# A change to a kernel

A Trainium2 kernel in raw Bass. Each change is traced through the code before it is run; then its result is given, and at the end why.

## The inputs

From the reference program:

~~~python
kernel_name = 'mk_seq_postln_d2_jaxref_r8_803dc7'
~~~

The reference program's inputs, by name, type and shape:

~~~text
L0_attn_x: float32 [4, 1024, 128]
L0_attn_W_Q: float32 [16, 64, 128]
L0_attn_W_K: float32 [16, 64, 128]
L0_attn_W_V: float32 [16, 64, 128]
L0_attn_W_O: float32 [16, 128, 64]
L0_ffn_Wq: float32 [128, 2560]
L0_ffn_Wkv: float32 [128, 5120]
L0_ffn_Ws: float32 [128, 40]
L0_ffn_Wd: float32 [128, 40]
L0_ffn_Wo: float32 [64, 640]
L1_attn_Wq: float32 [128, 1024]
L1_attn_Wk: float32 [128, 1024]
L1_attn_Wv: float32 [128, 1024]
L1_attn_Wo: float32 [1024, 128]
L1_attn_rel_bias: float32 [32, 16]
L1_ffn_Wg: float32 [128, 16]
L1_ffn_bg: float32 [16]
L1_ffn_w1: float32 [16, 128, 128]
L1_ffn_b1: float32 [16, 1]
L1_ffn_w2: float32 [16, 128, 128]
L1_ffn_b2: float32 [16, 1]
L1_ffn_w3: float32 [16, 128, 128]
L1_ffn_b3: float32 [16, 1]
~~~

## The kernel

This version passes the check below. Parts that the changes do not touch are left out, as marked.

~~~python
from contextlib import ExitStack
import numpy as np
import concourse.bass as bass
from concourse import mybir
F32 = mybir.dt.float32
F32R = mybir.dt.float32r
U32 = mybir.dt.uint32
ALU = mybir.AluOpType
ACT = mybir.ActivationFunctionType
X = mybir.AxisListType.X
ds = bass.ds
B, T, D = 4, 1024, 128
P = 128
NB = T // P
DH = 64
CH = 512
# ... lines 17 to 19 left out
E0, TOP = 5, 3
GW = E0 * DH
NBUCKET, MAXDIST = 32, 128
NE, TOPK = 16, 32
PR = 4
# ... lines 25 to 28 left out
NPAIR = 8
GP = B * NPAIR
STRIP = T + P
TAB_NEAR = T + 2 * P
TAB = TAB_NEAR + CH
LN = 6
# ... lines 35 to 41 stand in the diff
        self.units = [(c, j) for c in range(2) for j in range(4 * c + 4 if causal else NB)]
        self.U = len(self.units)
        self.at1 = 4 if causal else NB
        self.mx = [(i, c) for i in range(NB) for c in range(2) if not causal or 4 * c <= i]
        self.NMX = len(self.mx)
        self.mt_unit = 14
        self.mx_blocks = [2] * (self.U // 2)
        self.lead = sum(self.mx_blocks[self.U // 2 - (1 if causal else 2):])
        self.sums = 11 if causal else 14
        self.near_units = [u for u, (c, j) in enumerate(self.units) if self.near(c, j)]
    def lo(self, c, j):
        return max(0, j * P - c * CH) if self.causal else 0
    def near(self, c, j):
        lo, hi = max(j - 1, 4 * c), min(j + 2, 4 * c + 4)
# ... lines 56 to 85 left out
        after = p == 0 and b > 0
# ... lines 87 to 133 left out
def pair_stage(nc, cst, st, w, x_in, x_out, cut=None, bias=None):
    with ExitStack() as ctx:
# ... lines 136 to 140 left out
        def sem(name):
            used.append(cst.semaphore(f"{st.name}_{name}"))
            return used[-1]
        U, NMX, NZ = st.U, st.NMX, 9
        ah = sb("ah", [P, 3, T], F32R)
        al = sb("al", [P, 3, T], F32R)
        bh = sb("bh", [P, 3, T], F32R)
        bl = sb("bl", [P, 3, T], F32R)
# ... lines 149 to 170 left out
        misc = ps("misc", [P, CH])
        x_in_sem = [sem(f"x_in{n}") for n in range(2)]
        xT_full, xh_done, xl_done = sem("xT_full"), sem("xh_done"), sem("xl_done")
        ab_full, hi_done, lo_done = sem("ab_full"), sem("hi_done"), sem("lo_done")
# ... lines 175 to 203 left out
        def half(c):
            return slice(c * CH, (c + 1) * CH)
# ... lines 206 to 222 left out
        def _(pe):
            mm = nc.tensor.matmul
            before = None
            def misc_free():
# ... lines 227 to 237 left out
                elif kind == "xt":
                    pe.wait_ge(xl_done, 2 * of + k + 1)
# ... lines 240 to 243 left out
            def misc_job(job):
# ... lines 245 to 255 left out
                if job[0] == "mt":
# ... lines 257 to 260 left out
                    nc.tensor.transpose(misc[:, 0:P], m8[:, g % 2, :, :].rearrange("p a n -> p (a n)"),
                                        cst.ident[:, :]).then_inc(mt_full, 1)
                    return
                kind, of, k = job
                if kind == "item":
                    b, p = divmod(of, NPAIR)
                    if p == 0 and k == 0:
                        pe.wait_ge(xh_done, 2 * b + 2)
                        pe.wait_ge(xl_done, 2 * b + 2)
                    side, c, cols = 2 * (k // 2), k % 2, slice(p * P, (p + 1) * P)
# ... lines 271 to 274 left out
                elif kind == "v":
                    cols = slice((of % NPAIR) * P, (of % NPAIR + 1) * P)
# ... lines 277 to 303 left out
            def maxima(g, n):
                i, c = st.mx[n]
                if n == 0:
                    pe.wait_ge(hi_done, 4 * g + 4)
                pe.wait_ge(mx_read, NMX * g + n)
                hi = min(CH, (i + 1) * P - c * CH) if st.causal else CH
# ... lines 310 to 313 left out
            def scores(k):
# ... lines 315 to 320 left out
                lo, keys, r = st.lo(c, j), slice(j * P, (j + 1) * P), g % 3
                cols = slice(c * CH + lo, (c + 1) * CH)
# ... lines 323 to 332 left out
            def values(k):
# ... lines 334 to 345 left out
                lo, end = st.lo(c, j), u + 1 == U or u + 1 == st.at1
# ... lines 347 to 389 left out
        def _(act):
            def copy(out, src):
                return nc.scalar.activation(out, src, ACT.Copy)
            def misc_job(job):
# ... lines 394 to 403 left out
                if kind == "item":
# ... lines 405 to 407 left out
                    dst = ah if k < 2 else bh
# ... lines 409 to 427 left out
            def exponentials(k):
                g, u = divmod(k, U)
                c, j = st.units[u]
                if st.near(c, j):
                    at = g * len(st.near_units) + st.near_units.index(u)
# ... lines 433 to 438 left out
                lo = st.lo(c, j)
# ... lines 440 to 449 left out
            def copy_values(s):
# ... lines 451 to 454 left out
                copy(z[:, g % NZ, half(c)], pv[:, :]).then_inc(pv_read, 1)
# ... lines 456 to 465 left out
            for g, u, k, first, second in blocks():
# ... lines 467 to 476 left out
                for t in of_kind(first + second, ("cut",)):
                    act.wait_ge(raw_in, 16 * 6 * (t[1] + 1))
                    act.wait_ge(cut_out, 32 * t[1])
                    copy(side_hi[:, :], raw[:, :]).then_inc(cut_hi, 1)
# ... lines 481 to 485 left out
        def _(dve):
            tt, f32 = nc.vector.tensor_tensor, lambda a: a.bitcast(F32)
            def misc_job(job):
# ... lines 489 to 494 left out
                if kind == "item":
                    hi, lo = (ah, al) if k < 2 else (bh, bl)
                    cols = half(k % 2)
                    dve.wait_ge(hi_done, 4 * of + k + 1)
                    if of >= 3:
                        dve.wait_ge(st_full, (of - 2) * U)
                    tt(lo[:, of % 3, cols], misc[:, :], f32(hi[:, of % 3, cols]), ALU.subtract)\
                        .then_inc(lo_done, 1)
                elif kind == "xt":
# ... lines 504 to 507 left out
                    tt(xl[:, half(k)], misc[:, :], f32(xh[:, half(k)]), ALU.subtract).then_inc(xl_done, 1)
                else:
                    dve.wait_ge(t_full, 2 * of + k + 1)
                    x = x2[:, of % 2, 4 * k:4 * k + 4, :]
                    tt(x, x, misc[:, :].rearrange("p (i d) -> p i d", d=D), ALU.add).then_inc(res_done, 1)
            def maxima(g, n):
                i, c = st.mx[n]
                dve.wait_ge(mx_full, NMX * g + n + 1)
                if not st.biased:
                    nblk = min(4, i + 1 - 4 * c)
                    if 4 * c <= i < 4 * c + 4:
                        at = slice(i * P - c * CH, i * P - c * CH + P)
                        tt(mx[:, :, at], mx[:, :, at],
                           cst.mask.unsqueeze(1).to_broadcast([P, 2, P]), ALU.add).then_inc(m_mask, 1)
# ... lines 522 to 552 left out
            def max_rows(g):
                dve.wait_ge(mt_full, g + 1)
                if g >= 2:
                    dve.wait_ge(st_full, (g - 1) * U)
                for c in range(2):
                    tt(mr[:, g % 2, half(c)].rearrange("p (i n) -> p i n", n=P),
                       misc[:, 0:P].unsqueeze(1).to_broadcast([P, 4, P]),
                       cst.negp[:, 4 * c:4 * c + 4].unsqueeze(2).to_broadcast([P, 4, P]), ALU.mult)\
                        .then_inc(rows_done, 1)
            def near_biases(k):
# ... lines 563 to 567 left out
                lo, hi = st.near(c, j)
                s = sT[:, k % 2, :, (lo - 4 * c) * P:(hi - 4 * c) * P]
                at = (lo - (j - 1)) * P
                tt(s, s, near[:, g % 2, :, at:at + (hi - lo) * P], ALU.add).then_inc(bias_done, 1)
            def reciprocals(s, n):
                dve.wait_ge(rs_read, s + 1)
                cols = recip[:, s % 2, n * P:(n + 1) * P]
                nc.vector.reciprocal(cols, cols).then_inc(recip_done, 1)
            def layer_norm(b, n):
# ... lines 577 to 583 left out
                if n == 0:
                    ins = nc.vector.tensor_reduce(mean, x, X, ALU.add)
                elif n == 1:
                    ins = nc.vector.tensor_scalar(mean, mean, 1.0 / D, None, ALU.mult)
                elif n == 2:
                    ins = tt(x, x, wide(mean), ALU.subtract)
                elif n == 3:
                    dve.wait_ge(t_full, 2 * b + 2)
                    ins = tt(square, x, x, ALU.mult)
                elif n == 4:
                    ins = nc.vector.tensor_reduce(var, square, X, ALU.add)
                elif n == 5:
                    nc.vector.tensor_scalar(var, var, 1.0 / D, EPS, ALU.mult, ALU.add).then_inc(var_done, 1)
                    return
                else:
                    dve.wait_ge(rstd_done, b + 1)
                    ins = tt(x, x, wide(rstd[:, :]), ALU.mult)
                ins.then_inc(ln_step, 1)
# ... lines 602 to 621 left out
            for g, u, k, first, second in blocks():
# ... lines 623 to 638 left out
                for t in first + second:
# ... lines 640 to 643 left out
                    elif t[0] == "cut":
                        dve.wait_ge(cut_hi, t[1] + 1)
                        tt(side_lo[:, :], raw[:, :], f32(side_hi[:, :]), ALU.subtract).then_inc(cut_lo, 1)
# ... lines 647 to 656 left out
        def _(pool):
            def add(k):
                g, u = divmod(k, U)
                c, j = st.units[u]
                s, lo, p = 2 * g + c, st.lo(c, j), prob[:, k % PR, :, :]
# ... lines 662 to 665 left out
                if st.causal and j >= 4 * c:
                    pool.sem_inc(cst.copy_begun, 1)
                    nc.gpsimd.affine_select(out=p[:, :, lo:lo + P], in_=p[:, :, lo:lo + P],
                                            pattern=[[0, 2], [1, P]], base=0, channel_multiplier=-1,
                                            compare_op=ALU.is_ge, fill=0.0).then_inc(diag_done, 1)
# ... lines 671 to 684 left out
            def normalize(s):
# ... lines 686 to 688 left out
                nc.gpsimd.tensor_tensor(out, out, recip[:, s % 2, :], ALU.mult).then_inc(z_done, 1)
# ... lines 690 to 704 left out
        def _(sp):
# ... lines 706 to 731 left out
            def raw_weights(h):
                if h > 0:
                    sp.wait_ge(cut_lo, h)
                for at, q_at, first, end, q_first, q_end in ((0, 3 * P, 0, 3, 0, 2),
                                                             (CH, CH + 2 * P, 3, 5, 2, 5)):
                    kv = raw[:, at:at + (end - first) * P].rearrange("p (e a d) -> p e a d", a=2, d=DH)
                    cols = slice(h * GW + first * DH, h * GW + end * DH)
# ... lines 739 to 741 left out
                    cols = slice(h * GW + q_first * DH, h * GW + q_end * DH)
# ... lines 743 to 746 left out
            for g in range(GP):
# ... lines 748 to 756 left out
                if st.causal and g % 3 == 2 and g // 3 < HF:
                    for side, at, done in ((0, side_hi, cut_hi), (1, side_lo, cut_lo)):
                        sp.wait_ge(done, g // 3 + 1)
                        sp.dma_start(cut["dram"][g // 3, side, :, :], at[:, :].bitcast(F32)).then_inc(cut_out, 16)
            store(B - 1)
            sp.wait_ge(x_stored, 16 * B)
            if st.causal:
                sp.wait_ge(cut_out, 32 * HF)
        return used
# ... lines 766 to 773 stand in the diff
        b, p = divmod(g, self.NP)
        out = [[] for _ in range(self.U)]
        if g + 2 < self.GP:
            n = 0
            for u, count in enumerate(self.pj_steps):
                out[u] += [("pj", g + 2, n + k) for k in range(count)]
                n += count
        if g + 1 < self.GP:
            n = 0
            for u, count in enumerate(self.mx_steps):
                out[u] += [("mx", g + 1, n + k) for k in range(count)]
                n += count
            out[self.mt_unit].append(("mt", g + 1))
        if g + 1 < self.GP:
            for k in range(4):
                out[k].append(("item", g + 1, k))
# ... lines 790 to 823 stand in the diff
GMISC = ("item", "rs", "zt", "gt", "y", "t", "gx", "gl")
def gated_stage(nc, cst, st, w, x_in, x_out):
    with ExitStack() as ctx:
        used = []
# ... lines 828 to 831 left out
        def sem(name):
            used.append(cst.semaphore(f"{st.name}_{name}"))
            return used[-1]
        U, NMX, NP, GP = st.U, st.NMX, st.NP, st.GP
        NGATE, NW = 2 * HF * E0, 3 * GW
        ah = sb("ah", [P, 2, T], F32R)
        al = sb("al", [P, 2, T], F32R)
        bh = sb("bh", [P, 2, T], F32R)
        bl = sb("bl", [P, 2, T], F32R)
# ... lines 841 to 844 left out
        qkv = sb("qkv", [P, 3, NB, 3, P])
# ... lines 846 to 859 left out
        part = sb("part", [P, RINGP, 10 * DH])
# ... lines 861 to 873 left out
        misc = ps("misc", [P, CH])
# ... lines 875 to 877 left out
        top_step, top_done = sem("top_step"), sem("top_done")
        xh_done, xl_done = sem("xh_done"), sem("xl_done")
        px_full, py_full = sem("px_full"), sem("py_full")
        p_dve, p_act, p_done = sem("p_dve"), sem("p_act"), sem("p_done")
        ab_full, hi_done, lo_done = sem("ab_full"), sem("hi_done"), sem("lo_done")
# ... lines 883 to 890 left out
        gt_full, gT_done = sem("gt_full"), sem("gT_done")
        y_full, yT_done, t_full, res_done = sem("y_full"), sem("yT_done"), sem("t_full"), sem("res_done")
        ln_step, var_done, rstd_done = sem("ln_step"), sem("var_done"), sem("rstd_done")
        x_stored, set_up = sem("x_stored"), sem("set_up")
# ... lines 895 to 900 stand in the diff
            return slice(hd * DH, (hd + 1) * DH)
        def half(c):
            return slice(c * CH, (c + 1) * CH)
        def units():
            for g in range(GP):
                for u, (c, j) in enumerate(st.units):
                    yield g, u, g * U + u, c, j, schedule[g][u]
        def tail_pass(k):
            u = k % U
            if u == 2 and k > 2:
                return 2 * (k // U) - 1
            return 2 * (k // U) if u == st.at1 + 2 else None
        def summed(g, i):
            first = lambda pairs: 2 * NB * pairs - NB * -(-pairs // NP)
# ... lines 915 to 920 left out
        def step(g, n):
            return 2 * NB * g + n, n // NB, n % NB
# ... lines 923 to 928 left out
        def _(pe):
            mm = nc.tensor.matmul
            before = banks = borrowed = None
            def banks_free(bank):
# ... lines 933 to 935 left out
                if kind == "pj":
                    pe.wait_ge(p_act if bank else p_dve, E0 * (2 * NB * of + n + 1))
# ... lines 938 to 961 left out
            def misc_job(job):
                nonlocal before
                misc_free()
                before = job
                if job[0] == "rs":
                    s = job[1]
                    pe.wait_ge(sum_done, st.summed(st.last_of_pass(s) - 1))
                    for hd in range(2):
                        for n in range(4):
                            at = 4 * hd + n
                            last = mm(misc[:, at:at + 1], psum_p[:, s % 2, hd, n * P:(n + 1) * P],
                                      cst.ones[:, 0:1], start=True, stop=True)
                    last.then_inc(rs_full, 1)
# ... lines 975 to 984 stand in the diff
                        pe.wait_ge(x_in_sem[of % 3], 16 * (of // 3 + 1))
                    for n in range(4):
                        last = nc.tensor.transpose(misc[:, n * P:(n + 1) * P], x3[:, of % 3, 4 * k + n, :],
                                                   cst.ident[:, :])
                    last.then_inc(gx_full, 1)
                elif kind == "gl":
                    if of == 0 and k == 0:
                        pe.wait_ge(const_in, 16 * (2 + E0))
                    pe.wait_ge(xT_done, 2 * of + k + 1)
                    for n in range(4):
                        i = 4 * k + n
                        last = mm(misc[:, n * NGATE:(n + 1) * NGATE], xT[:, i * P:(i + 1) * P], wgate[:, :],
                                  start=True, stop=True)
                    last.then_inc(gl_full, 1)
                elif kind == "zt":
                    pe.wait_ge(pv_read, 2 * of + k + 1)
                    for n in range(4):
                        at = (4 * k + n) * P
# ... lines 1003 to 1005 left out
                elif kind == "gt":
                    pe.wait_ge(gsum_done, summed(NP * of + NP - 1, k))
# ... lines 1008 to 1012 left out
                elif kind == "y":
                    pe.wait_ge(gT_done, NB * of + 4 * k + 4)
                    for n in range(3):
                        rows = P if n < 2 else DH
                        last = mm(misc[:, :], wo_r[0:rows, n, :], gT[0:rows, n, :], start=n == 0, stop=n == 2)
                    last.then_inc(y_full, 1)
                else:
                    pe.wait_ge(yT_done, 2 * of + k + 1)
                    for n in range(4):
                        i = 4 * k + n
                        last = nc.tensor.transpose(misc[:, n * P:(n + 1) * P], yT[:, i * P:(i + 1) * P],
                                                   cst.ident[:, :])
                    last.then_inc(t_full, 1)
# ... lines 1026 to 1033 stand in the diff
                rows = slice(i * P, (i + 1) * P)
                for bank, cols, full in ((1, slice(CH, NW), py_full), (0, slice(0, CH), px_full)):
                    if other is not None:
                        pe.wait_ge(exp_done, other)
                    elif g >= 2:
                        banks_free(bank)
                    elif m >= 3:
                        pe.wait_ge(p_act if bank else p_dve, E0 * (m - 2))
                    o = step_bank(g, n, other)[:, bank, 0:cols.stop - cols.start]
                    mm(o, xh[:, rows], wr[:, hd, 0, cols], start=True, stop=False)
                    mm(o, xl[:, rows], wr[:, hd, 0, cols], start=False, stop=False)
                    mm(o, xh[:, rows], wr[:, hd, 1, cols], start=False, stop=True).then_inc(full, 1)
# ... lines 1046 to 1049 left out
            def maxima(g, n, other=None):
                nonlocal banks, borrowed
                i, c = st.mx[n]
                if n == 0:
                    pe.wait_ge(hi_done, 4 * g + 4)
# ... lines 1055 to 1067 left out
                else:
                    pe.wait_ge(p_dve, 2 * E0 * 2 * NB)
                    pe.wait_ge(p_act, 2 * E0 * 2 * NB)
# ... lines 1071 to 1075 left out
            def m_transpose(g):
                nonlocal banks
                pe.wait_ge(m_step, g + 1)
                banks = ("mt", g, 0)
                nc.tensor.transpose(mx[:, 0, 0:P], m8[:, g % 2, :, :].rearrange("p a n -> p (a n)"),
                                    cst.ident[:, :]).then_inc(mt_full, 1)
            def scores(g, u, k, c, j):
# ... lines 1083 to 1085 left out
                if borrowed is not None:
                    kind, of, n = borrowed
                    if kind == "pj":
                        pe.wait_ge(p_dve, E0 * (2 * NB * of + n + 1))
                        pe.wait_ge(p_act, E0 * (2 * NB * of + n + 1))
# ... lines 1091 to 1128 left out
            m_transpose(0)
            for g, u, k, c, j, todo in units():
                scores(g, u, k, c, j)
                steps = [t for t in todo if t[0] == "pj"]
                chunks = [t for t in todo if t[0] == "mx"]
# ... lines 1134 to 1139 stand in the diff
                    if t[0] in GMISC:
                        misc_job(t)
                if k >= 2:
# ... lines 1143 to 1150 stand in the diff
                if t[0] in GMISC:
                    misc_job(t)
        @block.scalar
        def _(act):
            def copy(out, src):
                return nc.scalar.activation(out, src, ACT.Copy)
            def misc_job(job):
                if job[0] == "rs":
                    return
                kind, of, k = job
                if kind == "item":
# ... lines 1162 to 1169 stand in the diff
                        act.wait_ge(xl_done, 2 * of)
                        act.wait_ge(gl_full, 2 * of)
                    copy(xT[:, half(k)], misc[:, :]).then_inc(xT_done, 1)
                elif kind == "gl":
                    act.wait_ge(gl_full, 2 * of + k + 1)
                    if of >= 2:
                        act.wait_ge(p_dve, E0 * 2 * NB * NP * (of - 1))
                    at = 4 * k * 2 * HF
                    nc.scalar.activation(
                        gate[:, of % 2, :, at:at + 8 * HF].rearrange("p e (i n) -> p i n e", i=4),
                        misc[:, 0:4 * NGATE].rearrange("p (i n e) -> p i n e", i=4, e=E0),
                        ACT.Sigmoid).then_inc(sig_done, 1)
                elif kind == "zt":
# ... lines 1183 to 1185 left out
                    copy(ztok[:, k, :, :, :].rearrange("p n a d -> p (n a d)"), misc[:, :])\
                        .then_inc(ztok_done, 1)
                elif kind == "gt":
# ... lines 1189 to 1192 left out
                    copy(gT[:, :, (k % 4) * P:(k % 4 + 1) * P],
                         misc[:, 0:3 * P].rearrange("p (k n) -> p k n", k=3)).then_inc(gT_done, 1)
                elif kind == "y":
                    act.wait_ge(y_full, 2 * of + k + 1)
                    if of > 0:
                        act.wait_ge(t_full, 2 * of)
                    copy(yT[:, half(k)], misc[:, :]).then_inc(yT_done, 1)
# ... lines 1200 to 1206 stand in the diff
                h, b = 2 * (g % NP) + hd, g // NP
                at = i * 2 * HF + h
                scale = lambda s, e: gate[:, b % 2, e, at + s * HF:at + s * HF + 1]
                if n == 0:
                    act.wait_ge(top_done, b + 1)
                if m >= RINGP:
                    act.wait_ge(p_done, 2 * (m - RINGP + 1))
                act.wait_ge(py_full, m + 1)
                bank = step_bank(g, n, other)
                out = part[:, m % RINGP, :]
# ... lines 1217 to 1230 left out
            def copy_values(s):
# ... lines 1232 to 1235 left out
                copy(z[:, half(c)], pv[:, :]).then_inc(pv_read, 1)
# ... lines 1237 to 1247 left out
            for g, u, k, c, j, todo in units():
# ... lines 1249 to 1254 left out
                for t in todo:
                    if t[0] in GMISC:
                        misc_job(t)
                    elif t[0] == "xs":
                        x_hi(t[1], t[2])
            copy_values(2 * GP - 1)
            for t in ending:
# ... lines 1262 to 1264 left out
        def _(dve):
            tt, f32 = nc.vector.tensor_tensor, lambda a: a.bitcast(F32)
            def misc_job(job):
                if job[0] == "rs":
                    row_shares(job[1])
                if job[0] not in ("item", "t"):
# ... lines 1271 to 1278 stand in the diff
                    tt(lo[:, of % 2, cols], misc[:, :], f32(hi[:, of % 2, cols]), ALU.subtract)\
                        .then_inc(lo_done, 1)
                else:
                    dve.wait_ge(t_full, 2 * of + k + 1)
                    x = x3[:, of % 3, 4 * k:4 * k + 4, :]
                    tt(x, x, misc[:, :].rearrange("p (i d) -> p i d", d=D), ALU.add).then_inc(res_done, 1)
            def row_shares(s):
                g, c = divmod(s, 2)
                b, h = g // NP, 2 * (g % NP)
                dve.wait_ge(rs_full, s + 1)
                nc.vector.reciprocal(recip[:, s % 2, :, :],
                                     misc[:, 0:8].rearrange("p (a i) -> p a i", a=2)).then_inc(rs_read, 1)
# ... lines 1291 to 1298 left out
            def masked(g, i):
# ... lines 1300 to 1304 left out
                tt(prod[:, i % 2, :, :, :],
                   ztok[:, i // 4, i % 4, :, :].unsqueeze(1).to_broadcast([P, E0, 2, DH]),
                   share[:, g % 2, :, i, :].unsqueeze(3).to_broadcast([P, E0, 2, DH]),
                   ALU.mult).then_inc(prod_done, 1)
            def project(g, n, other=None):
                m, hd, i = step(g, n)
                h, b = 2 * (g % NP) + hd, g // NP
                at = i * 2 * HF + h
# ... lines 1313 to 1315 left out
                if m >= RINGP:
                    dve.wait_ge(p_done, 2 * (m - RINGP + 1))
                dve.wait_ge(px_full, m + 1)
                bank = step_bank(g, n, other)
                out, more, n = part[:, m % RINGP, 0:3 * DH], part[:, m % RINGP, 3 * DH:6 * DH], 0
                for to, col, width, count, s in ((slice(DH, 3 * DH), 0, P, 3, 0), (slice(0, DH), 3 * P, DH, 2, 1)):
                    o = out[:, to]
                    for e in range(count):
                        src = bank[:, 0, col + e * width:col + (e + 1) * width]
                        if e == 0:
                            dve.wait_ge(p_act, E0 * m + s + 1)
                        else:
                            dve.wait_ge(p_dve, E0 * m + n)
                        nc.vector.scalar_tensor_tensor(o, src, scale(s, e), o if e else more[:, to],
                                                       ALU.mult, ALU.add).then_inc(p_dve, 1)
                        n += 1
# ... lines 1332 to 1364 stand in the diff
                i, c = st.mx[n]
                dve.wait_ge(mx_full, NMX * g + n + 1)
                bank = triple(n) if g == 0 else mx[:, :, :] if other is None else sT[:, (other + 1) % 2, :, :]
                nc.vector.tensor_reduce(bm[:, g % 2, :, i, c], bank, X, ALU.max).then_inc(mx_read, 1)
# ... lines 1369 to 1374 left out
            def max_rows(g):
                dve.wait_ge(mt_full, g + 1)
                if g >= 2:
                    dve.wait_ge(st_full, (g - 1) * U)
                for c in range(2):
                    tt(mr[:, g % 2, half(c)].rearrange("p (i n) -> p i n", n=P),
                       mx[:, 0, 0:P].unsqueeze(1).to_broadcast([P, 4, P]),
                       cst.negp[:, 4 * c:4 * c + 4].unsqueeze(2).to_broadcast([P, 4, P]), ALU.mult)\
                        .then_inc(rows_done, 1)
            def layer_norm(b, n):
# ... lines 1385 to 1392 left out
                if n == 0:
                    ins = nc.vector.tensor_reduce(mean, x, X, ALU.add)
                elif n == 1:
                    ins = nc.vector.tensor_scalar(mean, mean, 1.0 / D, None, ALU.mult)
                elif n == 2:
                    ins = tt(x, x, wide(mean), ALU.subtract)
                elif n == 3:
                    ins = tt(squared, x, x, ALU.mult)
                elif n == 4:
                    ins = nc.vector.tensor_reduce(var, squared, X, ALU.add)
                elif n == 5:
                    nc.vector.tensor_scalar(var, var, 1.0 / D, EPS, ALU.mult, ALU.add).then_inc(var_done, 1)
                    return
                else:
                    dve.wait_ge(rstd_done, b + 1)
                    ins = tt(x, x, wide(rstd[:, :]), ALU.mult)
                ins.then_inc(ln_step, 1)
# ... lines 1410 to 1425 left out
            max_rows(0)
            late = []
            for g, u, k, c, j, todo in units():
                for t in late:
                    misc_job(t)
                steps = [t for t in todo if t[0] == "pj"]
                chunks = [t for t in todo if t[0] == "mx"]
# ... lines 1433 to 1438 stand in the diff
                    if t[0] == "mx":
                        if t not in early:
# ... lines 1441 to 1448 stand in the diff
                        masked(t[1], t[2])
                    elif t[0] == "xs":
                        x_lo(t[1], t[2])
                    elif t[0] == "top":
                        top_experts(t[1], t[2])
                late = [t for t in todo if t[0] in GMISC]
            for t in ending:
                if t[0] == "zp":
# ... lines 1457 to 1462 left out
        def _(pool):
            def add(k):
# ... lines 1465 to 1478 left out
                nc.gpsimd.tensor_tensor(out, src, p, ALU.add).then_inc(sum_done, 1)
            def combine(g, n):
                m, hd, i = step(g, n)
                acc, two, q4 = (part[:, m % RINGP, at * DH:to * DH] for at, to in ((0, 3), (6, 9), (9, 10)))
                pool.wait_ge(p_act, E0 * (m + 1))
                nc.gpsimd.tensor_tensor(two[:, 0:DH], two[:, 0:DH], q4, ALU.add).then_inc(p_done, 1)
                pool.wait_ge(p_dve, E0 * (m + 1))
                if g >= 3:
                    pool.wait_ge(pv_done, (g - 3) * U + NB + i + 1)
                pool.wait_ge(p_done, 2 * m + 1)
                split = lambda a: a.rearrange("p (a d) -> p a d", a=3)
                nc.gpsimd.tensor_tensor(qkv[:, g % 3, i, :, heads(hd)], split(acc), split(two), ALU.add)\
                    .then_inc(p_done, 1)
            def gather(g, i):
                p, out = prod[:, i % 2, :, :, :], gsum[:, i, :, :]
                pool.wait_ge(prod_done, NB * g + i + 1)
                if g % NP == 0:
                    if g > 0:
                        pool.wait_ge(gt_full, NB * (g // NP - 1) + i + 1)
                    nc.gpsimd.tensor_tensor(out, p[:, :, 0, :], p[:, :, 1, :], ALU.add).then_inc(gsum_done, 1)
                    return
                pool.wait_ge(gsum_done, summed(g - 1, i))
                nc.gpsimd.tensor_tensor(out, out, p[:, :, 0, :], ALU.add).then_inc(gsum_done, 1)
                pool.wait_ge(gsum_done, summed(g, i) - 1)
                nc.gpsimd.tensor_tensor(out, out, p[:, :, 1, :], ALU.add).then_inc(gsum_done, 1)
# ... lines 1504 to 1510 left out
            for g, u, k, c, j, todo in units():
                add(k)
                for t in todo:
                    if t[0] == "pj":
                        combine(t[1], t[2])
                    elif t[0] == "zp":
# ... lines 1517 to 1523 stand in the diff
        def _(sp):
            def rows(x, b):
                return x[b, :, :].rearrange("(i p) d -> p i d", p=P)
            def load(b):
# ... lines 1528 to 1533 left out
            def weights(head):
                g, hd = divmod(head, 2)
                if g > 0:
                    sp.wait_ge(px_full, 2 * NB * (g - 1) + NB * (hd + 1))
# ... lines 1538 to 1540 left out
            for b in range(3):
                load(b)
                if b == 0:
                    sp.dma_start(wgate[:, 0:HF * E0], w["Ws"]).then_inc(const_in, 16)
                    sp.dma_start(wgate[:, HF * E0:], w["Wd"]).then_inc(const_in, 16)
# ... lines 1546 to 1560 left out
def attention_weights(nc, cst, st, w, wab, wv, wo, scratch, sT, bias, banks):
    with ExitStack() as ctx:
# ... lines 1563 to 1582 left out
        def _(sp):
# ... lines 1584 to 1586 left out
            for k, name in enumerate(names):
                dst = scratch[:, k, :]
                if turn:
                    src = w[name].rearrange("a h e -> (a h) e").rearrange("(t p) e -> p t e", p=P)
                    dst = dst.rearrange("p (t e) -> p t e", e=D)
                else:
                    src = w[name]
                sp.dma_start(dst, src).then_inc(loaded, 16)
# ... lines 1595 to 1653 left out
def expert_stage(nc, cst, w, x_in, out):
    with ExitStack() as ctx:
# ... lines 1656 to 1659 left out
        def sem(name):
            return cst.semaphore(f"m_{name}")
# ... lines 1662 to 1706 left out
        soft, e_done, top = sem("soft"), sem("e_done"), sem("top")
# ... lines 1708 to 1720 left out
        def _(sp):
# ... lines 1722 to 1729 left out
            for dst, name in ((w1, "w1"), (w2, "w2"), (w3, "w3")):
                sp.dma_start(dst[:, :, :], w[name].rearrange("e d o -> d e o")).then_inc(w_loaded, 16)
# ... lines 1732 to 1740 left out
            sp.wait_ge(top, 14)
# ... lines 1742 to 1747 left out
            for b in range(B):
                for dst, src in ((idx_p, idx_dram), (val_p, val_dram)):
                    rows = src[32 * b:32 * b + NE, :].rearrange("(g f) k -> (f k) g", f=4)
                    with nc.allow_non_contiguous_dma(reason="a column for each group of experts"):
                        sp.dma_start(dst[:, b, :], rows).then_inc(chosen, 16)
# ... lines 1753 to 1759 left out
        def _(pe):
# ... lines 1761 to 1789 left out
            def first_layer(q):
                for e in range(4 * q, 4 * q + 4):
                    if q >= 2:
                        pe.wait_ge(l1d, 4 * (q - 1))
                    at = q % 2 * CH + e % 4 * P
# ... lines 1795 to 1803 left out
            def third_layer(q):
                pe.wait_ge(l2d, 4 * q + 4)
                for b in range(B):
                    for e4 in range(4):
                        e, at = 4 * q + e4, q % 2 * CH + b * P
# ... lines 1809 to 1811 left out
            def scatter(b):
# ... lines 1813 to 1815 left out
                for c in range(2):
                    for eg in range(EG):
                        cols = slice(c * CH, (c + 1) * CH)
# ... lines 1819 to 1846 left out
        def _(act):
# ... lines 1848 to 1860 left out
            def first_layer(q):
                for e in range(4 * q, 4 * q + 4):
# ... lines 1863 to 1865 left out
                    at = q % 2 * CH + e % 4 * P
# ... lines 1867 to 1893 left out
            for b in range(B):
                for c in range(2):
                    cols = slice(c * CH, (c + 1) * CH)
# ... lines 1897 to 1904 left out
        def _(dve):
# ... lines 1906 to 1953 left out
            def results(q):
                dve.wait_ge(l3, q + 1)
                for b in range(B):
                    at = q % 2 * CH + b * P
# ... lines 1958 to 2014 left out
class Constants:
    def __init__(self, nc, ctx):
        self.nc, self.ctx, self.spent = nc, ctx, []
    def semaphore(self, name):
# ... lines 2019 to 2028 left out
def constants(nc, ctx, table):
    cst = Constants(nc, ctx)
# ... lines 2031 to 2033 left out
    cst.ident = raw[:, C_IDENT:C_IDENT + P]
    cst.ones = raw[:, C_ONES:C_ONES + DH]
    cst.tok = raw[:, C_TOK:C_TOK + NB]
    cst.negp = raw[:, C_NEGP:C_NEGP + NB]
    cst.rowsel = raw[:, C_ROWSEL:C_ROWSEL + NB]
    cst.mask = raw[:, C_MASKM:C_MASKM + P]
    cst.minus_half = sb("minus_half", [P, NB])
    cst.copy_begun = cst.semaphore("copy_begun")
# ... lines 2042 to 2051 left out
def build(nc, a, out):
    with ExitStack() as ctx:
        cst = constants(nc, ctx, a["const"])
        x = [a["L0_attn_x"]] + [nc.dram_tensor(f"x{n}", (B, T, D), F32, kind="Internal").ap()
                                for n in (1, 2, 3)]
        half = HF * GW
# ... lines 2058 to 2123 left out
~~~

## The check

Each version is built for the chip and then run in the instruction-level simulator with its race detector on. The run must end, and the outputs must be finite and agree with the reference within bounds. A version can fail by a data race, a semaphore race, a deadlock, NaN or inf, wrong values, a read of memory that it has not written, or a refusal by the build. The simulator fills memory that was never written with NaN and refuses most reads of bytes that still belong to an earlier tile.

## Change 1, to the kernel above

~~~diff
--- before.py
+++ after.py
@@ -35,7 +35,7 @@
 ROWS = 16
 NROW = P // ROWS
 RINGP = 5
-TOPS, TOPC = E0 + 1, 8 + 3 * (E0 - 1)
+TOPS, TOPC = 4 + 3 * (E0 - 1), 8 + 3 * (E0 - 1)
 class Pairs:
     def __init__(self, name, causal, biased, scale):
         self.name, self.causal, self.biased, self.scale = name, causal, biased, scale
@@ -766,8 +766,9 @@
 class Gated(Pairs):
     def __init__(self, name, scale):
         super().__init__(name, False, False, scale)
-        self.mx_steps = [0] * 4 + [1] * 6 + [2, 2, 3, 3, 0, 0]
-        self.pj_steps = [2] * 4 + [1] * 8 + [0] * 4
+        self.mt_unit = 15
+        self.mx_steps = [0] * 4 + [1] * 6 + [2] * 5 + [0]
+        self.pj_steps = [1] * self.U
         self.NP = HF // 2
         self.GP = B * self.NP
     def jobs(self, g):
@@ -790,34 +791,30 @@
         if g > 0:
             out[4].append(("zt", g - 1, 1))
             out[5].append(("rs", 2 * g - 1))
-            for i in range(4, NB):
-                out[3 + i].append(("zp", g - 1, i))
+            for i in range(NB):
+                out[i if i < 4 else 3 + i].append(("zp", g - 1, i))
         out[10].append(("rs", 2 * g))
         out[11].append(("zt", g, 0))
-        for i in range(4):
-            out[12 + i].append(("zp", g, i))
         gated, ranked = {0: 1, 3: 2, 7: 3}.get(g), {1: 1, 4: 2, 8: 3}.get(g)
         if gated is not None:
             for u, job in ((6, ("gx", gated, 0)), (7, ("gx", gated, 1)), (8, ("gl", gated, 0)),
-                           (9, ("gl", gated, 1)), (10, ("top", gated, 0)), (11, ("top", gated, 1)),
-                           (14, ("top", gated, 2))):
+                           (9, ("gl", gated, 1))):
                 out[u].append(job)
         if ranked is not None:
-            for k, u in enumerate((8, 9, 11)):
-                out[u].append(("top", ranked, 3 + k))
+            for n, u in enumerate((0, 1, 2, 3, 4, 4, 5, 5, 6, 6, 7, 7, 7, 8, 9, 9)):
+                out[u].append(("top", ranked, n))
         if p == 0 and b > 0:
-            for u, job in ((6, ("gt", b - 1, 0)), (7, ("gt", b - 1, 1)), (8, ("gt", b - 1, 2)),
-                           (9, ("gt", b - 1, 3)), (12, ("y", b - 1, 0)), (13, ("gt", b - 1, 4)),
-                           (14, ("gt", b - 1, 5)), (15, ("gt", b - 1, 6))):
+            for u, job in ((4, ("gt", b - 1, 0)), (5, ("gt", b - 1, 1)), (6, ("gt", b - 1, 2)),
+                           (7, ("gt", b - 1, 3)), (8, ("y", b - 1, 0)), (10, ("gt", b - 1, 4)),
+                           (11, ("gt", b - 1, 5)), (12, ("gt", b - 1, 6)), (13, ("gt", b - 1, 7)),
+                           (14, ("y", b - 1, 1))):
                 out[u].append(job)
         if p == 1 and b > 0:
-            for u, job in ((6, ("gt", b - 1, 7)), (7, ("y", b - 1, 1)), (8, ("t", b - 1, 0)),
-                           (9, ("t", b - 1, 1))):
-                out[u].append(job)
-        if p == 1 and b + 1 < B:
-            for k in range(2):
-                out[12 + k].append(("xs", b + 1, k))
-        for n, (of, u) in enumerate(((1, 13), (1, 14), (1, 15), (2, 2), (2, 3), (2, 6), (2, 7))):
+            out[0].append(("t", b - 1, 0))
+            out[1].append(("t", b - 1, 1))
+        if b + 1 < B and p in (1, 2):
+            out[13 if p == 1 else 0].append(("xs", b + 1, p - 1))
+        for n, (of, u) in enumerate(((1, 4), (1, 4), (1, 5), (1, 6), (2, 4), (2, 4), (2, 6))):
             if p == of and b > 0:
                 out[u].append(("ln", b - 1, n))
         return out
@@ -895,6 +892,7 @@
         w_dram, const_in = w["cut"], sem("const_in")
         schedule = [st.jobs(g) for g in range(GP)]
         ending = [("gt", B - 1, i) for i in range(4)] + [("rs", 2 * GP - 1), ("zt", GP - 1, 1), ("y", B - 1, 0)]
+        ending = [("zp", GP - 1, i) for i in range(4)] + ending
         ending += [("zp", GP - 1, i) for i in range(4, NB)] + [("gt", B - 1, i) for i in range(4, NB)]
         ending += [("t", B - 1, 0), ("y", B - 1, 1), ("t", B - 1, 1)]
         def heads(hd):
@@ -975,10 +973,10 @@
                     return
                 kind, of, k = job
                 if kind == "item":
-                    pe.wait_ge(p_done, 2 * 2 * NB * (of + 1))
+                    pe.wait_ge(p_done, 2 * step(of, NB + 4 * (k // 2) + 4)[0])
                     for n in range(4):
                         last = nc.tensor.transpose(misc[:, n * P:(n + 1) * P],
-                                                   qkv[:, of % 3, 4 * (k % 2) + n, k // 2, :], cst.ident[:, :])
+                                                   qkv[:, of % 3, 4 * (k // 2) + n, k % 2, :], cst.ident[:, :])
                     last.then_inc(ab_full, 1)
                 elif kind == "gx":
                     if k == 0:
@@ -1026,8 +1024,8 @@
             def project(g, n, other=None):
                 nonlocal banks, borrowed
                 m, hd, i = step(g, n)
-                if n == 0:
-                    pe.wait_ge(xl_done, 2 * (g // NP) + 2)
+                if n in (0, 4):
+                    pe.wait_ge(xl_done, 2 * (g // NP) + 1 + n // 4)
                 if n % NB == 0:
                     head = 2 * g + hd
                     pe.wait_ge(w_in[head % 2], 16 * (head // 2 + 1))
@@ -1134,6 +1132,8 @@
                 early = 1 if steps else 2
                 for t in chunks[:early]:
                     maxima(t[1], t[2], second(todo, t, k))
+                if ("mt", g + 1) in todo:
+                    m_transpose(g + 1)
                 for n, t in enumerate(steps):
                     project(t[1], t[2], k if n == 0 else None)
                 for t in todo:
@@ -1143,8 +1143,6 @@
                     values(k - 2)
                 for t in chunks[early:]:
                     maxima(t[1], t[2])
-                if ("mt", g + 1) in todo:
-                    m_transpose(g + 1)
             for k in range(GP * U - 2, GP * U):
                 values(k)
             for t in ending:
@@ -1162,8 +1160,8 @@
                     act.wait_ge(ab_full, 4 * of + k + 1)
                     if of >= 2:
                         act.wait_ge(st_full, (of - 1) * U)
-                    dst = ah if k < 2 else bh
-                    copy(dst[:, of % 2, half(k % 2)], misc[:, :]).then_inc(hi_done, 1)
+                    dst = bh if k % 2 else ah
+                    copy(dst[:, of % 2, half(k // 2)], misc[:, :]).then_inc(hi_done, 1)
                 elif kind == "gx":
                     act.wait_ge(gx_full, 2 * of + k + 1)
                     if of > 0:
@@ -1200,7 +1198,7 @@
             def x_hi(b, c):
                 act.wait_ge(xT_done, 2 * b + 2)
                 if b > 0:
-                    act.wait_ge(px_full, 2 * NB * NP * b)
+                    act.wait_ge(px_full, 2 * NB * NP * b - 4 * (1 - c))
                 copy(xh[:, half(c)], xT[:, half(c)]).then_inc(xh_done, 1)
             def project(g, n, other=None):
                 m, hd, i = step(g, n)
@@ -1271,8 +1269,8 @@
                     return
                 kind, of, k = job
                 if kind == "item":
-                    hi, lo = (ah, al) if k < 2 else (bh, bl)
-                    cols = half(k % 2)
+                    hi, lo = (bh, bl) if k % 2 else (ah, al)
+                    cols = half(k // 2)
                     dve.wait_ge(hi_done, 4 * of + k + 1)
                     if of >= 2:
                         dve.wait_ge(st_full, (of - 1) * U)
@@ -1332,33 +1330,35 @@
             def x_lo(b, c):
                 dve.wait_ge(xh_done, 2 * b + c + 1)
                 tt(xl[:, half(c)], xT[:, half(c)], f32(xh[:, half(c)]), ALU.subtract).then_inc(xl_done, 1)
-            def top_experts(b, k):
+            def top_experts(b, n):
                 gates, kept = gate[:, b % 2, :, :], keep[:, :, :]
-                at = TOPC * b + E0 + 3 * (k - 1)
-                if k == 0:
+                k, part = divmod(n + 2, 3)
+                if n == 0:
                     dve.wait_ge(sig_done, 2 * b + 2)
                     for e in range(E0):
                         nc.vector.memset(kept[:, e, :], float(E0 - 1 - e)).then_inc(top_step, 1)
-                elif k < E0:
+                    return
+                dve.wait_ge(top_step, TOPC * b + E0 + n - 1)
+                if k < E0:
                     later, earlier, won = slice(k, E0), slice(0, E0 - k), beats[:, 0:E0 - k, :]
-                    dve.wait_ge(top_step, at)
-                    tt(won, gates[:, earlier, :], gates[:, later, :], ALU.is_ge).then_inc(top_step, 1)
-                    dve.wait_ge(top_step, at + 1)
-                    tt(kept[:, later, :], kept[:, later, :], won, ALU.add).then_inc(top_step, 1)
-                    dve.wait_ge(top_step, at + 2)
-                    tt(kept[:, earlier, :], kept[:, earlier, :], won, ALU.subtract).then_inc(top_step, 1)
+                    if part == 0:
+                        ins = tt(won, gates[:, earlier, :], gates[:, later, :], ALU.is_ge)
+                    elif part == 1:
+                        ins = tt(kept[:, later, :], kept[:, later, :], won, ALU.add)
+                    else:
+                        ins = tt(kept[:, earlier, :], kept[:, earlier, :], won, ALU.subtract)
+                elif part == 0:
+                    ins = nc.vector.tensor_scalar(kept, kept, float(TOP) - 0.5, None, ALU.is_lt)
+                elif part == 1:
+                    ins = tt(gates, gates, kept, ALU.mult)
                 else:
-                    dve.wait_ge(top_step, at)
-                    nc.vector.tensor_scalar(kept, kept, float(TOP) - 0.5, None, ALU.is_lt)\
-                        .then_inc(top_step, 1)
-                    dve.wait_ge(top_step, at + 1)
-                    tt(gates, gates, kept, ALU.mult).then_inc(top_step, 1)
                     if b >= 2:
                         dve.wait_ge(share_done, 2 * NP * (b - 1))
-                    nc.vector.tensor_copy(
+                    ins = nc.vector.tensor_copy(
                         keep_d[:, b % 2, :, :, :],
-                        kept.rearrange("p e (i s h) -> p e i s h", i=NB, s=2)[:, :, :, 1, :])\
-                        .then_inc(top_step, 1)
+                        kept.rearrange("p e (i s h) -> p e i s h", i=NB, s=2)[:, :, :, 1, :])
+                ins.then_inc(top_step, 1)
+                if n == TOPS - 1:
                     dve.wait_ge(top_step, TOPC * (b + 1))
                     dve.sem_inc(top_done, 1)
             def maxima(g, n, other=None):
@@ -1433,6 +1433,8 @@
                 early = chunks[:1] if steps else chunks[:2]
                 for t in early:
                     maxima(t[1], t[2], second(todo, t, k))
+                if ("mt", g + 1) in todo:
+                    max_rows(g + 1)
                 for n, t in enumerate(steps):
                     project(t[1], t[2], k if n == 0 else None)
                 for t in todo:
@@ -1441,8 +1443,6 @@
                             maxima(t[1], t[2])
                         if t[2] == NMX - 1:
                             head_maxima(t[1])
-                    elif t[0] == "mt":
-                        max_rows(t[1])
                     elif t[0] == "ln":
                         layer_norm(t[1], t[2])
                     elif t[0] == "zp":
@@ -1517,7 +1517,7 @@
                         gather(t[1], t[2])
                     elif t[0] == "ln" and t[2] == 5:
                         root(t[1])
-            for i in range(4, NB):
+            for i in range(NB):
                 gather(GP - 1, i)
             root(B - 1)
         @block.sync
~~~

### Trace

1. Hunks in order.
- `TOPS`: 6 becomes 16. `TOPC` stays 20.
- `Gated.__init__`: `mt_unit` 15, new `mx_steps`, `pj_steps` of one per unit.
- `jobs`: `zp` 0..3 move to the next pair. `top` is split into 16 steps. `gt`, `y`, `t`, `xs` and `ln` change units.
- `ending` gains four `zp`.
- PE `item`: `k//2` is now the token half and `k%2` the side, with a new `p_done` count.
- PE `project`: `xl_done` is waited per half.
- PE `m_transpose` moves ahead of the projections.
- ACT `item`, `x_hi`; DVE `item`, `top_experts`, `max_rows` placement.
- Pool tail: `gather` over all 8.

2. Step counts. U = 16, NMX = 16. `mx_steps` = 0·4 + 6 + 10 + 0 = 16, and `pj_steps` = 16 = 2·NB. Units 10 to 14 each hold two `mx` and one `pj`; units 0 to 15 each hold one `pj`.

3. `top_experts`. Step n=0 does five memsets. n=1 gives divmod(3,3) = (1,0), n=12 gives (4,2), and n=13..15 give k=5, parts 0..2. Increments are 5+15 = 20 = `TOPC`. The wait `E0 + n - 1` is 5 at n=1 and 19 at n=15, which is exactly the count before each step. The local name `part` hides the ring buffer only inside this function, which does not use the ring. The unit tuple has 16 entries. Agrees.

4. Items. Does k=0 read unfinished `qkv` blocks? It transposes i = 0..3 of both heads, that is steps n = 0..3 and 8..11. `2 * step(of, NB + 4 * (k // 2) + 4)[0]` is 2(16·of+12) for k=0,1 and 2(16·of+16) for k=2,3. Each step gives two `p_done` increments, so both counts cover the reads. ACT and DVE use the same side and half mapping. `maxima` still waits `hi_done` for 4g+4.

5. `xh` reuse. `x_hi(b, 0)` waits `px_full` for 16·NP·b − 4. The last four steps, n = 12..15, have i = 4..7, so the first half has no reader left. The `px_full` increment is on the last matmul of a step, after both `xh` and `xl` reads, and the Trainium skill's TensorE page says matmuls complete in program order. On the consumer side n=0 waits 2b+1 and n=4 waits 2b+2, matching halves 0 and 1. Closed by `pe.wait_ge(xl_done, 2 * (g // NP) + 1 + n // 4)`.

6. `m_transpose` at unit 15. `m_step` comes from `head_maxima` at unit 14 (n = NMX−1), and unit 15 has no `mx`. PE transposes before projecting, and DVE runs `max_rows` before projecting, so the order matches. The one projection borrows `sT` through `other=k`, so the `mx` bank is not taken in between.

7. `misc` jobs sharing a unit. Previously no unit paired two of them in this way. Now, for p = 0 and b > 0:
- unit 4: `zt`, `gt 0`
- unit 5: `rs 2g-1`, `gt 1`
- unit 10: `rs 2g`, `gt 4`
- unit 11: `zt`, `gt 5`

For p = 1: units 0 and 1 hold `item` and `t`.

All of them use the one `misc` bank. PE's second job calls `misc_free()` with `before` set to the first. The body of `misc_free` is left out. But `rs` leaves its sums in `misc[:, 0:8]`, DVE reads them with `nc.vector.reciprocal(... misc[:, 0:8] ...).then_inc(rs_read, 1)`, and a following `gt` writes columns `0:3 * P` that cover them. A free after `rs` therefore has to mean that `rs_read` has arrived.

8. When does DVE serve `rs`? `late = [t for t in todo if t[0] in GMISC]` is set at the end of a unit, and `for t in late: misc_job(t)` runs at the start of the next one. So `rs_read` for a job of unit u comes only after DVE has finished all of unit u. The question is whether unit u on DVE needs anything that PE issues after its second misc job.

9. Units 0 and 1, p = 1. PE issues scores, project, `item`, then `t`, which waits for `lo_done`. DVE's unit 0 needs `px_full` (issued before the misc jobs) and the `zp` work, whose `zt` was in an earlier unit. There is no `mx` here. DVE reaches the next unit, gives `lo_done`, then waits for `t_full`. No cycle.

10. Unit 5, p = 0. There is one `mx`, taken early (`early = 1 if steps else 2`), before the misc jobs. DVE ends the unit, serves `rs`, and PE goes on. No cycle.

11. Unit 10, p = 0, b = 1: g = NP, the first batch turn. `todo` holds one `pj`, two `mx`, `zp 7`, `rs 2g`, `gt (0,4)`. Steps exist, since g+2 < GP.
- PE: scores; `maxima` for the first chunk; project; `rs`; then `gt`, whose `misc_free()` waits for `rs_read` = 2g+1. After that would come `values(k - 2)`, and only then `for t in chunks[early:]: maxima(t[1], t[2])`, the second chunk.
- DVE: `early = chunks[:1]`; first chunk; project; then in the todo loop `if t not in early` calls `maxima` for the second chunk, which starts with `dve.wait_ge(mx_full, NMX * g + n + 1)`. Its `rs` would be served at unit 11.

12. PE waits for `rs_read`, which DVE gives only after the second chunk's reduction. DVE waits for the `mx_full` of that chunk, which PE issues only after the `gt`. Can another source raise either? `mx_full` comes from PE's maxima, and `rs_read` from `row_shares`, which is called only through DVE's `misc_job`. Both queues are in order at their waits, so this is a cycle on every schedule. In the earlier version unit 10 held `rs` without a `gt` (these were at 6..9 and 13..15), so PE's next misc job came at unit 11, after the late chunk.

13. Remaining places. `ending` puts `zp` 0..3 ahead of the last `gt`, and Pool's tail gathers all 8, which agrees. `keep_d` at b=2 waits `share_done` for 2·NP, whose last `rs` sits at unit 5 and is served by unit 6, ahead of the copy at unit 9.

14. Weighing. The index changes hold. The cycle at unit 10 of the first pair of batch 1 is certain, given that `misc_free` protects `misc` after `rs`; without that wait it would be a race on `misc`. The forecast is a deadlock.

Verdict before the run: it deadlocks (chance of passing: 4 in 100).

### Result

The version deadlocked.

~~~text
DeadlockException: Deadlock detected!
simulate(): machine quiescent with 6 timeline(s) still parked — deadlock:
  Core 0: PE waits for DVE, DVE waits for PE.
  Core 0: PE is stuck at I-17975 (EventSemaphore, just before kernel.py:1009): s0_hi_done (Sem108) is 8 and must be >= 9. DVE I-28540 (Reciprocal, kernel.py:1287) would add 1, but comes 3 instructions after I-28534, where DVE is stuck; 551 more instructions would add to it.
  Core 0: DVE is stuck at I-28534 (TensorReduce, kernel.py:1368): s0_pv_done (Sem119) is 87 and must be >= 88. PE I-17986 (Matmult, kernel.py:1071) would add 1, but comes 9 instructions after I-17975, where PE is stuck; 206 more instructions would add to it.
  Core 0: SP is stuck at I-34325 (DMACopy, kernel.py:1538): s0_yT_done (Sem127) is 107 and must be >= 112. PE I-18009 (Matmult, kernel.py:1043) would add 1, but comes 27 instructions after I-17975, where PE is stuck; 290 more instructions would add to it.
  Core 0: ACT is stuck at I-24518 (EventSemaphore, just before kernel.py:1154): s0_x_in0 (Sem102) is 4 and must be >= 5. PE I-17978 (Matmult, kernel.py:1009) would add 1, but comes 3 instructions after I-17975, where PE is stuck; 543 more instructions would add to it.
  Core 0: PL is stuck at I-32447 (EventSemaphore, just before kernel.py:1501): s0_xT_full (Sem104) is 31 and must be >= 32. PE I-34611 (Matmult, kernel.py:261) would add 1, but comes 4265 instructions after I-17975, where PE is stuck; 136 more instructions would add to it.
~~~

## Trying a fix

Steps 11 and 12 found this cycle. With four pairs per batch, `s0_hi_done` 8 against 9 is the `rs_read` wait for pass 8; `s0_pv_done` 87 against 88 is `mx_full` for g=5, n=7. `gt` 4 needs a unit without `rs` and a late chunk: unit 9.

~~~diff
--- before.py
+++ after.py
@@ -806,5 +806,5 @@
         if p == 0 and b > 0:
             for u, job in ((4, ("gt", b - 1, 0)), (5, ("gt", b - 1, 1)), (6, ("gt", b - 1, 2)),
-                           (7, ("gt", b - 1, 3)), (8, ("y", b - 1, 0)), (10, ("gt", b - 1, 4)),
+                           (7, ("gt", b - 1, 3)), (8, ("y", b - 1, 0)), (9, ("gt", b - 1, 4)),
                            (11, ("gt", b - 1, 5)), (12, ("gt", b - 1, 6)), (13, ("gt", b - 1, 7)),
                            (14, ("y", b - 1, 1))):
~~~

Unit 10 then holds `rs` alone, so PE reaches its late chunk before unit 11 asks for `rs_read`. `gt` 4 still follows `zp` 4 of unit 7 and `y` 0 of unit 8, and unit 9 has a single chunk. Unit 11 waits between its two jobs only for ACT, which serves `zt` in that unit. The remaining risk is a second fault in left-out waits, which the early stop hid. Chance of passing: 77 in 100.

The patched version passed the check.

The pass bears out the circular wait, and moving `gt` 4 cures it by order rather than by an added wait; the patched version was not run on a chip. Only that job's place at unit 10 is given up. The forecast's "only for ACT" is false: `gt` 5 also has `pe.wait_ge(gsum_done, summed(NP * of + NP - 1, k))`, which Pool raises. What it says of unit 11's wait for ACT rests on left-out lines.

## Why change 1 failed

The deciding rule comes from the code: two in-order streams, each waiting for a later instruction of the other, cannot go on. Before the change, `rs` was the last `misc` job in unit 10, so PE issued the late chunk before `misc_free()` could ask for `rs_read`. A chip would hang too: the Trainium skill's page "Debugging Trainium Hangs" lists unsatisfiable semaphore waits as a cause.

The trace in hindsight. Steps 11 and 12 decided it, with step 8 supplying DVE's deferred `rs`. Step 7 rested on the left-out body of `misc_free`; the stuck wait, which a DVE `Reciprocal` would raise, settles that it waits for the `rs` read. The message's count of 9 also gives NP = 4, which the trace kept as a symbol. The patched version keeps the pairs of units 4, 5 and 11, and `item` with `t` at units 0 and 1, and it passed, as steps 9 and 10 expected of units 0, 1 and 5.

To carry over. When jobs on one shared buffer are rescheduled so that two fall in one unit, check whether the reader of the first is deferred past work that the writer issues only after the second.
